# Two transformer layers with ternary and NF4 feed-forward weights

A Trainium2 kernel in raw Bass, and a series of changes to it. Each change is traced through the code, then its result is given.

The kernel runs two layers over four batches: attention with layer normalization, then a feed-forward part with ternary weights in layer 0 and NF4 weights in layer 1. Each engine has its own instruction stream, and hand-placed semaphores order the streams. The NF4 matrix w3 is dequantized in four parts: Pool scales a part in `nraw3`, ScalarE issues 15 relus per part into two `nrel` slots, and VectorE adds each into the single accumulator `nacc` and applies the block scales. ScalarE's `w3_hi` then copies `nacc` to `n3h`, and VectorE's `w3_lo` stores `nacc` minus `n3h` in `n3l`, after which both are transposed into `w3h` and `w3l`. `n3.rel` and `n3.stt` pass the slots between the two engines, and `n3.dq` and `n3.hi` guard `nacc` while the first batch of `ffn1` runs over its 11 values of `j`.

## The inputs

The reference program's inputs, by name, type and shape:

~~~text
L0_attn_x: float32 [4, 512, 512]
L0_attn_Wqkv: float32 [512, 384]
L0_attn_bqkv: float32 [384]
L0_attn_Wo: float32 [128, 512]
L0_attn_bo: float32 [512]
L0_ffn_gate_w: float32 [2048, 512]
L0_ffn_gate_scale: float32 [2048, 1]
L0_ffn_up_w: float32 [2048, 512]
L0_ffn_up_scale: float32 [2048, 1]
L0_ffn_down_w: float32 [512, 2048]
L0_ffn_down_scale: float32 [512, 1]
L1_attn_Wqkv: float32 [512, 384]
L1_attn_bqkv: float32 [384]
L1_attn_Wo: float32 [128, 512]
L1_attn_bo: float32 [512]
L1_ffn_w1: float32 [1376, 512]
L1_ffn_w2: float32 [1376, 512]
L1_ffn_w3: float32 [512, 1376]
~~~

## The kernel

This version passes the check below. Parts that the changes do not touch are left out, as marked.

~~~python
from contextlib import ExitStack
import numpy as np
import concourse.bass as bass
from concourse import mybir
F32 = mybir.dt.float32
F16 = mybir.dt.float16
BF16 = mybir.dt.bfloat16
F8 = mybir.dt.float8e4
I32 = mybir.dt.int32
ALU = mybir.AluOpType
ACT = mybir.ActivationFunctionType
AX = mybir.AxisListType
RMAX = bass.bass_isa.ReduceOp.max
P = 128
B, SEQ, H = 4, 512, 512
D = H // 4
KT = H // P
TT = SEQ // P
F0 = 2048
NT0 = F0 // P
F1 = 1376
NT1 = -(-F1 // P)
LASTROWS = F1 - (NT1 - 1) * P
SCALE = float(D) ** -0.5
EPS = 1e-5
BLK = 64
STRIPE = NT1 * P
SBLK = STRIPE // BLK
NSTR = 2 * KT * NT1 * P // STRIPE
PAIR = 2 * F1
PBLK = PAIR // BLK
NATW = 2 * F1 + 32
XS_BITS = 11
XSCALE = 2.0 ** XS_BITS
WBITS = 13
TINY = 2.0 ** -60
NF4 = np.array([-1.0, -0.6961928009986877, -0.5250730514526367, -0.39491748809814453,
                -0.28444138169288635, -0.18477343022823334, -0.09105003625154495, 0.0,
                0.07958029955625534, 0.16093020141124725, 0.24611230194568634,
                0.33791524171829224, 0.44070982933044434, 0.5626170039176941,
                0.7229568362236023, 1.0], np.float32)
BOUNDS = (NF4[:-1] + NF4[1:]) * np.float32(0.5)
STEPS = NF4[1:] - NF4[:-1]
NB = len(BOUNDS)
BIG = 2.0 ** 60
SHARE_0 = [0, 0, 0, 1, 2, 3, 3, 3, 3]
SHARE = [[0, 1, 2, 1, 2, 2, 1, 3, 3, 0, 0, 0, 0, 0, 0, 0], [0, 0, 0, 0, 0, 0, 0, 0, 0, 0, 2, 2, 3, 3, 3, 2]]
SPLIT = 9
SHARE_A = [(0, 2), (2, 3), (2, 3), (0, 3)]
SHARE_F = [[3, 3, 3, 3, 3, 0, 0, 0, 0, 0, 0], [0, 0, 0, 0, 0, 2, 3, 3, 2, 2, 3]]
def build(nc, io):
    ctx = ExitStack()
    with ctx:
        def sb(name, shape, dt=F32):
            return ctx.enter_context(nc.sbuf_tensor(name, shape, dt))
        def sem(name):
            return ctx.enter_context(nc.semaphore(name))
        def wait(eng, s, n):
            if not isinstance(n, int) or n > 0:
                eng.wait_ge(s, n)
        x_nat = sb("x_nat", [P, B * TT * H])
        xh = sb("xh", [P, KT, B * SEQ], F16)
        xl = sb("xl", [P, KT, B * SEQ], F16)
        reg_t = sb("reg_t", [P, 12288])
        reg_a = sb("reg_a", [P, 11264])
        reg_n = sb("reg_n", [P, 5632 + 2048])
        sring = sb("sring", [P, 2, SEQ])
        wqkv = sb("wqkv", [P, 1536])
        wo = sb("wo", [P, H])
        bo_bc = sb("bo_bc", [P, H])
        sc_bc = sb("sc_bc", [P, H])
        bv_bc = sb("bv_bc", [P, 2, D])
        idf = sb("idf", [P, P])
        idh = sb("idh", [P, P], F16)
        ones = sb("ones", [P, P])
        bcol = sb("bcol", [P, 2, 3])
        bqs = sb("bqs", [P, 2])
        g_sc = sb("g_sc", [P, NT0])
        u_sc = sb("u_sc", [P, NT0])
        g1_sc = sb("g1_sc", [P, NT1])
        u1_sc = sb("u1_sc", [P, NT1])
        tmp16 = sb("tmp16", [P, 26])
        asum = sb("asum", [P, 12])
        asum3 = sb("asum3", [P, 3])
        thr = sb("thr", [P, 3, 2])
# ... lines 86 to 91 left out
        NAM = 2 * KT * NT1 * 2 + 2 * PBLK
# ... lines 93 to 97 left out
        def view(reg, lo, words, dt=F32):
            v = reg[:, lo:lo + words]
            return v if dt == F32 else v.bitcast(dt)
        tg = view(reg_t, 0, 4096, F16).rearrange("p (k f) -> p k f", k=KT)
        tu = view(reg_t, 4096, 4096, F16).rearrange("p (k f) -> p k f", k=KT)
# ... lines 103 to 125 left out
        def attn_bufs(reg, at):
            return dict(qT=view(reg, at, 512), kT=view(reg, at + 512, 512), v=view(reg, at + 1024, 512),
                        oT=view(reg, at + 1536, 512),
                        pr=view(reg, at + 2048, 2048).rearrange("p (t k) -> p t k", t=TT),
                        pT=view(reg, at + 4096, 2048).rearrange("p (t q) -> p t q", t=TT))
        diag3 = view(reg_t, 11776, 2 * P)
        nraw3 = [nraw, wqkv[:, 0:STRIPE]]
        am3 = [nraw, view(reg_n, 2816, STRIPE)]
        ytmp = view(reg_n, 0, TT * H)
        tq3_groups = [(t, r, s0, ns) for t in range(2) for r in range(2) for s0, ns in ((0, 8), (8, NT1 - 8))]
        bufs = [attn_bufs(reg_a, 0), attn_bufs(reg_t, 5632)]
        def tq3_bank(i, part):
            return ((y_ps, bank[0:4])[i // 4])[(2 * i + part) % 4]
        bank = [ctx.enter_context(nc.psum_tensor(f"bank{i}", [P, 512], F32)) for i in range(8)]
        bank16 = [t[:, :].bitcast(F16) for t in bank]
# ... lines 141 to 151 left out
        s_w1 = sem("s_w1")
        s_nraw = sem("s_nraw")
        s_raw3 = [sem("s_raw30"), sem("s_raw31")]
        s_out = sem("s_out")
        p_init = sem("p_init")
# ... lines 157 to 211 left out
            def __init__(self, tag):
                self.xn = sem(tag + "_xn")
                self.rel = sem(tag + "_rel")
                self.stt = sem(tag + "_stt")
                self.dq = sem(tag + "_dq")
                self.hi = sem(tag + "_hi")
                self.lo = sem(tag + "_lo")
                self.tq_mm = sem(tag + "_tq_mm")
                self.tq_a = sem(tag + "_tq_a")
                self.tq_d = sem(tag + "_tq_d")
# ... lines 222 to 224 left out
        n3 = QuantSems("n3")
        stream = ([("sum", m, c) for m in range(3) for c in range(4)]
                  + [("tern", 0, c) for c in range(4)] + [("amax", 0, c) for c in range(2)]
                  + [("tern", 1, c) for c in range(4)] + [("amax", 0, 2), ("amax", 0, 3), ("amax", 1, 0)]
                  + [("tern", 2, c) for c in range(4)] + [("amax", 1, c) for c in range(1, 4)])
        def chunk_user(n):
            return {"sum": a_sum, "tern": v_tern, "amax": v_raw}[stream[n][0]]
        def used_count(n):
            return sum(stream[i][0] == stream[n][0] for i in range(n + 1))
        w3_part = [(t, half, half * SBLK, SBLK if half == 0 else PBLK - SBLK) for t in range(2) for half in range(2)]
        def chunk_src(kind, m, c):
            if kind == "amax":
                return io["w12n"][4 * m + c], STRIPE
            return io["tern"][m][c], 2048
        def tern_dst(m, c):
            return (tg, tu)[m][:, c, :] if m < 2 else td[:, 4 * c:4 * c + 4, :].rearrange("p k f -> p (k f)")
        def tern_mode(m):
            return {"saturate": False} if m == 2 else {}
        def chunk_wait(eng, n):
            eng.wait_ge(s_raw[n % 2], 16 * (n // 2 + 1))
        block = ctx.enter_context(nc.Block())
        @block.sync
        def _(sp):
# ... lines 248 to 256 left out
            def load_x(b):
                sp.dma_start(x_nat[:, b * TT * H:(b + 1) * TT * H].rearrange("p (t f) -> p t f", t=TT),
                             io["xn"][b]).then_inc(s_xn[b], 16)
# ... lines 260 to 276 left out
            def load_stripe(s):
                src = io["w12n"][s] if isinstance(s, int) else \
                    io["w12n"][bass.ds(s, 1), :, :].rearrange("a p f -> p (a f)")
                sp.dma_start(nraw, src).then_inc(s_nraw, 16)
            def copy_x(b):
                sp.wait_ge(ff[0].ln, b + 1)
                o = b * (TT * H)
                dst = x_nat[:, o:o + TT * H] if isinstance(b, int) else x_nat[:, bass.ds(o, TT * H)]
                sp.dma_start(dst, xs).then_inc(ff[0].xcp, 16)
            n_last = len(stream) - 1
            sp.wait_ge(v_raw, used_count(n_last))
            load_stripe(0)
            sp.wait_ge(nf.rel, NB)
            load_stripe(1)
            with sp.Fori(1, B) as b:
                sp.wait_ge(nf.rel, b * (2 * NB))
                load_stripe(b * 2)
                copy_x(b - 1)
                sp.wait_ge(nf.rel, b * (2 * NB) + NB)
                load_stripe(b * 2 + 1)
            def load_w3(c, dst, done):
                t, _, b0, nb = w3_part[c]
                sp.dma_start(dst[:, 0:nb * BLK], io["w3n"][t][:, b0 * BLK:(b0 + nb) * BLK]).then_inc(done, 16)
            sp.wait_ge(nf.rel, NSTR * NB)
            load_w3(2, am3[0], s_am3[0])
            sp.wait_ge(nf.dq, NSTR)
            load_w3(1, am3[1], s_am3[1])
            copy_x(B - 1)
            sp.wait_ge(v_am3, 2)
            load_w3(3, am3[1], s_am3[1])
            load_w3(0, am3[0], s_am3[0])
            for c in range(1, len(w3_part)):
                if c == 1:
                    sp.wait_ge(at[1].v_mm, B)
                else:
                    sp.wait_ge(n3.rel, (c - 1) * NB)
                load_w3(c, nraw3[c % 2], s_raw3[c % 2])
            with sp.Fori(0, B) as b:
                sp.wait_ge(ff[1].ln, b + 1)
                sp.dma_start(io["out"][bass.ds(b, 1), :, :, :].rearrange("a p t f -> p (a t) f"),
                             x_nat[:, bass.ds(b * (TT * H), TT * H)].rearrange("p (t f) -> p t f", t=TT)
                             ).then_inc(s_out, 16)
            sp.wait_ge(s_out, 16 * B)
        @block.gpsimd
        def _(pool):
            pool.memset(idf[:, :], 0.0).then_inc(p_init, 1)
            pool.memset(ones[:, :], 1.0).then_inc(p_init, 1)
            pool.wait_ge(p_init, 2)
            pool.affine_select(out=idf[:, :], in_=idf[:, :], compare_op=ALU.not_equal, fill=1.0, base=0,
                               pattern=[[-1, P]], channel_multiplier=1).then_inc(p_init, 1)
            pool.wait_ge(p_init, 3)
            pool.tensor_copy(idh[:, :], idf[:, :]).then_inc(p_init, 1)
            pool.wait_ge(v_init, 1)
            pool.partition_all_reduce(fac[:, 1:2], fac[:, 0:1], P, RMAX).then_inc(p_red, 1)
            def add_bo(l, b):
                a = at[l]
                for t in range(TT):
                    v = x_nat[:, (b * TT + t) * H:(b * TT + t + 1) * H]
                    pool.tensor_tensor(v, v, bo_bc[:, :], ALU.add).then_inc(a.xb, 1)
            pool.wait_ge(s_const, 16 * 7)
            for b in range(B):
                pool.wait_ge(s_xn[b], 16)
                add_bo(0, b)
            pool.wait_ge(v_wmax, 1)
            pool.partition_all_reduce(fac[:, 5:6], fac[:, 4:5], P, RMAX).then_inc(p_red, 1)
            def lo0(n, j):
                f = ff[0]
                pool.wait_ge(f.hi, n + 1)
                pool.tensor_tensor(lring[:, j % 4, :], sring[:, j % 2, :], hring[:, j % 4, :],
                                   ALU.subtract).then_inc(f.lo, 1)
            def norm_stripe(s):
                pool.wait_ge(s_nraw, 16 * (s + 1))
                v = nraw.rearrange("p (b c) -> p b c", c=BLK)
                r = rc[:, bass.ds(s * SBLK, SBLK)].unsqueeze(2).to_broadcast([P, SBLK, BLK])
                pool.tensor_tensor(v, v, r, ALU.mult).then_inc(nf.xn, 1)
            def add_x(b):
                f = ff[0]
                pool.wait_ge(f.y_rd, 4 * b + 4)
                for t in range(TT):
                    off = (b * TT + t) * H
                    xn = x_nat[:, bass.ds(off, H)] if not isinstance(b, int) else x_nat[:, off:off + H]
                    tile = xs[:, t * H:(t + 1) * H]
                    m = pool.tensor_tensor(tile, tile, xn, ALU.add)
                m.then_inc(f.xb, 1)
            def body(b, first):
                for j in range(NT0):
                    lo0(b * NT0 + j, j)
                    if j == (2 if first else 0):
                        if first:
                            pool.wait_ge(v_rc, 1)
                        norm_stripe(2 * b)
                    if j == SPLIT:
                        norm_stripe(2 * b + 1)
                    if j == 1 and not first:
                        add_x(b - 1)
            body(0, True)
            with pool.Fori(1, B) as b:
                body(b, False)
            add_x(B - 1)
            pool.wait_ge(v_init, 4)
            pool.partition_all_reduce(fac[:, 9:10], fac[:, 8:9], P, RMAX).then_inc(p_red, 1)
            def norm_w3(c):
                t, half, b0, nb = w3_part[c]
                if c == 0:
                    pool.wait_ge(v_rc, 2)
                else:
                    pool.wait_ge(s_raw3[c % 2], 16 * ((c + 1) // 2))
                v = nraw3[c % 2][:, 0:nb * BLK].rearrange("p (b c) -> p b c", c=BLK)
                k0 = 8 * SBLK + t * PBLK + b0
                r = rc[:, k0:k0 + nb].unsqueeze(2).to_broadcast([P, nb, BLK])
                pool.tensor_tensor(v, v, r, ALU.mult).then_inc(n3.xn, 1)
            pool.wait_ge(s_w1, 32)
            for b in range(B):
                pool.wait_ge(ff[0].xcp, 16 * (b + 1))
                pool.wait_ge(ff[0].xlo, 4 * (b + 1))
                add_bo(1, b)
                if b == 0:
                    norm_w3(0)
                if b == B - 1:
                    norm_w3(1)
            def body1(b, first):
                f = ff[1]
                for j in range(NT1):
                    n = b * NT1 + j
                    pool.wait_ge(f.hi, n + 1)
                    pool.tensor_tensor(hl1[:, j, :], sring[:, j % 2, :],
                                       hh1[:, j, :], ALU.subtract).then_inc(f.lo, 1)
                    if first:
                        if j == 0:
                            norm_w3(2)
                        if j == 6:
                            norm_w3(3)
            body1(0, True)
            with pool.Fori(1, B) as b:
                body1(b, False)
        @block.scalar
        def _(act):
            def load_xT(b):
                act.dma_start(xT, io["xT"][b]).then_inc(s_xT, 16)
            load_xT(0)
            act.wait_ge(v_init, 2)
            def sum_abs(m):
                for c in range(4):
                    n = stream.index(("sum", m, c))
                    chunk_wait(act, n)
                    act.activation(raw2[n % 2], raw2[n % 2], ACT.Abs,
                                   accum_out=asum[:, 4 * m + c:4 * m + c + 1]).then_inc(a_sum, 1)
            def compare(m, c):
                n = stream.index(("tern", m, c))
                chunk_wait(act, n)
                act.wait_ge(v_misc, 2)
                i = 4 * m + c
                wait(act, v_tern, i - 1)
                act.activation(below[i % 2], raw2[n % 2], ACT.Relu, scale=BIG, bias=thr[:, m, 1:2])
                act.drain()
                act.activation(below[i % 2], below[i % 2], ACT.Exp, scale=-BIG).then_inc(a_neg, 1)
            def q_evac(l, b):
                a, u = at[l], bufs[l]
                act.wait_ge(a.q_mm, b + 1)
                sc = SCALE if l == 0 else fac[:, 7:8]
                act.activation(u["qT"], q_ps[:, :], ACT.Identity, bias=bqs[:, l:l + 1], scale=sc).then_inc(a.q_sb, 1)
            def x_hi(a, kt, src, b):
                act.activation(xh[:, kt, bass.ds(b * SEQ, SEQ)] if not isinstance(b, int) else
                               xh[:, kt, b * SEQ:(b + 1) * SEQ], src[:, :], ACT.Copy, scale=XSCALE).then_inc(a.xhi, 1)
# ... lines 441 to 484 left out
            def last_x_hi(a):
                for kt in range(KT):
                    act.wait_ge(a.xt_mm, 4 * (B - 1) + kt + 1)
                    x_hi(a, kt, roll[kt], B - 1)
            def relus_w3(c, k0, n):
                w = w3_part[c][3] * BLK
                for k in range(k0, k0 + n):
                    if k == 0:
                        act.wait_ge(n3.xn, c + 1)
                    m = c * NB + k
                    if m >= 2:
                        act.wait_ge(n3.stt, m - 1)
                    act.activation(nrel[m % 2][:, 0:w], nraw3[c % 2][:, 0:w], ACT.Relu, scale=BIG,
                                   bias=-BIG * float(BOUNDS[k])).then_inc(n3.rel, 1)
            def relu_a(b, i):
                k0 = sum(sum(p) for p in SHARE_A[:b]) + sum(SHARE_A[b][:i])
                relus_w3(0, k0, SHARE_A[b][i])
            def w3_hi(c):
                t, half, b0, nb = w3_part[c]
                w = nb * BLK
                act.wait_ge(n3.dq, c + 1)
                if half == 0:
                    wait(act, n3.tq_mm, 8 * t)
                act.activation(n3h[:, half * STRIPE:half * STRIPE + w], nacc[:, 0:w], ACT.Copy).then_inc(n3.hi, 1)
            def w3_tq_hi(i):
                t, r, s0, ns = tq3_groups[i]
                act.wait_ge(n3.tq_mm, 2 * i + 1)
                act.activation(w3h[:, s0:s0 + ns, (2 * t + r) * P:(2 * t + r + 1) * P],
                               tq3_bank(i, 0)[:, :].bitcast(F16)[:, 0:ns * P].rearrange(
                                   "p (s f) -> p s f", f=P), ACT.Copy).then_inc(n3.tq_a, 1)
            def ffn0():
                f = ff[0]
                def tq_hi(s, j):
                    e = (j + 1) % 2
                    for i, (pb, s0, ns) in enumerate(((g_ps[e], 0, 8), (g_ps[1 - e], 8, 3))):
                        act.wait_ge(f.tq_mm, 4 * s + (1, 3)[i])
                        act.activation(w12h[:, bass.ds(s * NT1 + s0, ns), :],
                                       pb[:, :].bitcast(F16)[:, 0:ns * P].rearrange("p (s f) -> p s f", f=P),
                                       ACT.Copy).then_inc(nf.tq_a, 1)
                def body(b, first):
                    for j in range(NT0):
                        n = b * NT0 + j
                        half = int(j >= SPLIT)
                        s = 2 * b + half
                        act.wait_ge(f.g_mm, n + 1)
                        wait(act, f.lo, n - 1 if not first or j >= 2 else 0)
                        act.activation(sring[:, j % 2, :], g_ps[j % 2][:, :], ACT.Silu,
                                       scale=g_sc[:, j:j + 1]).then_inc(f.silu, 1)
                        share = SHARE_0 if first and half == 0 else SHARE[half]
                        k0 = sum(share[:j])
                        for k in range(k0, k0 + share[j]):
                            if k == 0:
                                act.wait_ge(nf.xn, s + 1)
                            m = s * NB + k
                            if not (first and half == 0 and k < 2):
                                act.wait_ge(nf.stt, m - 1)
                            act.activation(nrel[(k + half) % 2], nraw, ACT.Relu, scale=BIG,
                                           bias=-BIG * float(BOUNDS[k])).then_inc(nf.rel, 1)
                        act.wait_ge(f.h, n + 1)
                        wait(act, f.d_mm, n - 3 if not first or j >= 4 else 0)
                        act.activation(hring[:, j % 4, :], sring[:, j % 2, :], ACT.Copy).then_inc(f.hi, 1)
                        if first and j == 1:
                            last_x_hi(at[0])
                        if j == SPLIT or (j == 0 and not first):
                            sd = s - 1
                            act.wait_ge(nf.dq, sd + 1)
                            wait(act, f.tq_mm, 4 * sd if not (first and j == SPLIT) else 0)
                            act.activation(nhi, nacc, ACT.Copy).then_inc(nf.hi, 1)
                        if j == 2 and not first:
                            tq_hi(2 * b - 1, j)
                        if j == SPLIT + 2:
                            tq_hi(2 * b, j)
                        if j == 6 and not first:
                            for kt, pb in enumerate((g_ps[1], u_ps[1], g_ps[0], u_ps[0])):
                                act.wait_ge(f.xt_mm, 4 * (b - 1) + kt + 1)
                                x_hi(f, kt, pb, b - 1)
                body(0, True)
                with act.Fori(1, B) as b:
                    body(b, False)
                act.wait_ge(nf.dq, NSTR)
                act.wait_ge(f.tq_mm, 4 * (NSTR - 1))
                act.activation(nhi, nacc, ACT.Copy).then_inc(nf.hi, 1)
                tq_hi(NSTR - 1, NT0 - 1)
            def ffn1():
                f = ff[1]
                def body(b, first):
                    for j in range(NT1):
                        n = b * NT1 + j
                        act.wait_ge(f.g_mm, n + 1)
                        if not first or j >= 2:
                            act.wait_ge(f.lo, n - 1 if j else n)
                        act.activation(sring[:, j % 2, :], g_ps[j % 2][:, :], ACT.Silu,
                                       scale=g1_sc[:, j:j + 1]).then_inc(f.silu, 1)
                        act.wait_ge(f.h, n + 1)
                        act.activation(hh1[:, j, :], sring[:, j % 2, :], ACT.Copy).then_inc(f.hi, 1)
                        if first and j == 1:
                            last_x_hi(at[1])
                        if first:
                            if j in (0, 5):
                                w3_hi(j // 5)
                            for c in (1, 2):
                                relus_w3(c, sum(SHARE_F[c - 1][:j]), SHARE_F[c - 1][j])
                            if j in (8, 9):
                                w3_tq_hi(2 * (j - 8))
                                w3_tq_hi(2 * (j - 8) + 1)
                    if first:
                        relus_w3(2, sum(SHARE_F[1]), NB - sum(SHARE_F[1]))
                        w3_hi(2)
                        relus_w3(3, 0, NB)
                        w3_hi(3)
                        for i in range(4, 8):
                            w3_tq_hi(i)
                body(0, True)
                with act.Fori(1, B) as b:
                    body(b, False)
            attention(0)
            ffn0()
            attention(1)
            ffn1()
        @block.tensor
        def _(pe):
            def operands(l, b):
                if l == 0:
                    return [(wqkv[:, :].rearrange("p (k f) -> p k f", k=KT), xT, 0)]
                wh = wq_h.rearrange("p (k f) -> p k f", k=KT)
                wl = wq_l.rearrange("p (k f) -> p k f", k=KT)
                return [(wh, xh, b * SEQ), (wh, xl, b * SEQ), (wl, xh, b * SEQ)]
            def project_qk(l, b):
                a = at[l]
                if l == 0:
                    pe.wait_ge(s_xT, 16 * (b + 1))
                else:
                    pe.wait_ge(ff[0].xlo, 4 * (b + 1))
                passes = operands(l, b)
                np_ = KT * len(passes)
                for part, (ps, mm, used) in enumerate(((q_ps, a.q_mm, a.q_sb), (k_ps, a.k_mm, a.k_sb))):
                    wait(pe, used, b)
# ... lines 622 to 641 left out
            def transpose_x(src, done, banks, kts):
                for kt in kts:
                    for t in range(TT):
                        m = pe.transpose(banks[kt][:, t * P:(t + 1) * P], src[:, t * H + kt * P:t * H + (kt + 1) * P],
                                         idf[:, :])
                    m.then_inc(done, 1)
# ... lines 648 to 704 left out
            def last_transpose_x(a, y_rd):
                pe.wait_ge(y_rd, 4 * B)
                pe.wait_ge(a.ln, B)
                transpose_x(x_nat[:, (B - 1) * TT * H:B * TT * H], a.xt_mm, roll, range(KT))
            def ffn0():
                f = ff[0]
                def down(n, j):
                    pe.wait_ge(f.lo, n + 1)
                    pe.ldweights(hring[:, j % 4, 0:P], tile_position=(0, 0))
                    pe.wait_ge(v_tern, 12)
                    for part, ring in enumerate((hring, lring)):
                        for t in range(TT):
                            m = pe.matmul(y_ps[t][:, :], ring[:, j % 4, t * P:(t + 1) * P], td[:, j, :],
                                          start=(j == 0 and part == 0), stop=(j == NT0 - 1 and part == 1))
                    m.then_inc(f.d_mm, 1)
# ... lines 720 to 777 left out
                for j in (NT0 - 2, NT0 - 1):
                    down((B - 1) * NT0 + j, j)
                tq(NSTR - 1, NT0 - 1, B * NT0 - 1, True)
            def ffn1():
                f = ff[1]
# ... lines 783 to 848 left out
            ffn0()
            pe.wait_ge(nf.tq_a, 2 * NSTR)
            pe.wait_ge(nf.tq_d, 2 * NSTR)
            pe.wait_ge(s_w1, 32)
            attention(1)
            ffn1()
        @block.vector
        def _(dve):
            TS, TTo, STT = dve.tensor_scalar, dve.tensor_tensor, dve.scalar_tensor_tensor
            def pow2_of(out, src):
                TS(out, src, TINY, None, ALU.max)
                dve.drain()
                o = out.bitcast(I32)
                TS(o, o, 0x7F800000, None, ALU.bitwise_and)
                dve.drain()
            def inverse_pow2(out, p2, bits):
                m = TS(out.bitcast(I32), p2.bitcast(I32), -1.0, float((254 + bits) << 23), ALU.mult, ALU.add)
                dve.drain()
                return m
            def tern(m, c):
                n = stream.index(("tern", m, c))
                chunk_wait(dve, n)
                i = 4 * m + c
                dve.wait_ge(a_neg, i + 1)
                STT(out=tern_dst(m, c), in0=raw2[n % 2], scalar=thr[:, m, 0:1], in1=below[i % 2], op0=ALU.is_ge,
                    op1=ALU.subtract, **tern_mode(m)).then_inc(v_tern, 1)
            def absmax(m, c):
                n = stream.index(("amax", m, c))
                chunk_wait(dve, n)
                k0 = (4 * m + c) * SBLK
                dve.tensor_reduce(am[:, k0:k0 + SBLK], raw2[n % 2][:, 0:STRIPE].rearrange("p (b c) -> p b c", c=BLK),
                                  AX.X, ALU.max, apply_absolute_value=True).then_inc(v_raw, 1)
            def sums():
                dve.wait_ge(a_sum, 12)
                dve.tensor_reduce(asum3[:, :], asum[:, :].rearrange("p (m c) -> p m c", c=4), AX.X,
                                  ALU.add).then_inc(v_misc, 1)
            def thresholds():
                dve.wait_ge(t_misc, 1)
                TS(thr[:, :, 0], misc_ps[:, 0:3], 1.0 / (F0 * H), -float(np.float32(0.7)), ALU.mult, ALU.mult)
                dve.drain()
                TS(thr[:, :, 1], thr[:, :, 0], BIG, None, ALU.mult).then_inc(v_misc, 1)
                dve.drain()
            def ln_stats(src):
                for t in range(TT):
                    dve.bn_stats(stats[:, t, :], src(t))
                dve.drain()
                for t in range(TT):
                    dve.bn_aggr(mv[:, t, :], stats[:, t, :])
                dve.drain()
# ... lines 898 to 912 left out
            def ln_apply(src, dst, done):
                for t in range(TT):
                    m = TS(dst(t), src(t), mv[:, t, 0:1], nv[:, 1, t:t + 1], ALU.subtract, ALU.mult)
                m.then_inc(done, 1)
            def layernorm(src, dst, done):
                ln_stats(src)
                ln_rsqrt()
                ln_apply(src, dst, done)
            def x_lo(a, kt, src, b):
                c = slice(b * SEQ, (b + 1) * SEQ) if isinstance(b, int) else bass.ds(b * SEQ, SEQ)
                STT(out=xl[:, kt, c], in0=src[:, :], scalar=XSCALE, in1=xh[:, kt, c], op0=ALU.mult,
                    op1=ALU.subtract).then_inc(a.xlo, 1)
            def attention(l):
                a, u = at[l], bufs[l]
                def k_evac(b):
                    dve.wait_ge(a.k_mm, b + 1)
                    if l == 0:
                        TS(u["kT"], k_ps[:, :], bcol[:, 0, 1:2], None, ALU.add).then_inc(a.k_sb, 1)
                    else:
                        TS(u["kT"], k_ps[:, :], fac[:, 6:7], bcol[:, 1, 1:2], ALU.mult, ALU.add).then_inc(a.k_sb, 1)
# ... lines 933 to 943 left out
                def tile(b):
                    return lambda t: x_nat[:, (b * TT + t) * H:(b * TT + t + 1) * H]
                k_evac(0)
                v_evac(0)
# ... lines 948 to 1008 left out
            def last_x_lo(a):
                for kt in range(KT):
                    dve.wait_ge(a.xhi, 4 * (B - 1) + kt + 1)
                    x_lo(a, kt, roll[kt], B - 1)
            def stt(ph, k, w, slot, m):
                dve.wait_ge(ph.rel, m + 1)
                if k == 0:
                    TS(nacc[:, 0:w], nrel[slot][:, 0:w], float(STEPS[0]), float(NF4[0]), ALU.min,
                       ALU.add).then_inc(ph.stt, 1)
                else:
                    STT(out=nacc[:, 0:w], in0=nrel[slot][:, 0:w], scalar=float(STEPS[k]), in1=nacc[:, 0:w],
                        op0=ALU.min, op1=ALU.add).then_inc(ph.stt, 1)
                dve.drain()
            def dequant(ph, scales, nb):
                v = nacc[:, 0:nb * BLK].rearrange("p (b c) -> p b c", c=BLK)
                TTo(v, v, scales.unsqueeze(2).to_broadcast([P, nb, BLK]), ALU.mult).then_inc(ph.dq, 1)
            def ffn0():
                f = ff[0]
                def nf_lo(s):
                    dve.wait_ge(nf.hi, s + 1)
                    TTo(nlo, nacc, nhi, ALU.subtract).then_inc(nf.lo, 1)
                    dve.drain()
                def tq_lo(s, j):
                    e = (j + 1) % 2
                    for i, (pb, s0, ns) in enumerate(((u_ps[e], 0, 8), (u_ps[1 - e], 8, 3))):
                        dve.wait_ge(f.tq_mm, 4 * s + (2, 4)[i])
                        dve.tensor_copy(w12l[:, bass.ds(s * NT1 + s0, ns), :],
                                        pb[:, :].bitcast(F16)[:, 0:ns * P].rearrange("p (s f) -> p s f", f=P)
                                        ).then_inc(nf.tq_d, 1)
                def tile_of(t):
                    return xs[:, t * H:(t + 1) * H]
                def scale_y(b):
                    dve.wait_ge(f.d_mm, NT0 * (b + 1))
                    for t in range(TT):
                        TTo(tile_of(t), y_ps[t][:, :], sc_bc[:, :], ALU.mult).then_inc(f.y_rd, 1)
                def body(b, first):
                    for j in range(NT0):
# ... lines 1046 to 1073 left out
                        elif j == 10:
                            split_wqkv1()
                        share = SHARE_0 if first and half == 0 else SHARE[half]
                        k0 = sum(share[:j])
                        for k in range(k0, k0 + share[j]):
                            stt(nf, k, STRIPE, (k + half) % 2, s * NB + k)
                        if j == 9 and not first:
                            dve.wait_ge(f.xcp, b * 16)
# ... lines 1082 to 1094 left out
                with dve.Fori(1, B) as b:
                    body(b, False)
                nf_lo(NSTR - 1)
                scale_y(B - 1)
                tq_lo(NSTR - 1, NT0 - 1)
            def steps_w3(c, k0, n):
                w = w3_part[c][3] * BLK
                for k in range(k0, k0 + n):
                    stt(n3, k, w, (c * NB + k) % 2, c * NB + k)
            def steps_a(b, i):
                k0 = sum(sum(p) for p in SHARE_A[:b]) + sum(SHARE_A[b][:i])
                steps_w3(0, k0, SHARE_A[b][i])
            def w3_dequant(c):
                t, _, b0, nb = w3_part[c]
                k0 = 8 * SBLK + t * PBLK + b0
                dequant(n3, am[:, k0:k0 + nb], nb)
            def w3_lo(c):
                _, half, _, nb = w3_part[c]
                w, cs = nb * BLK, half * STRIPE
                dve.wait_ge(n3.hi, c + 1)
                TTo(n3l[:, cs:cs + w], nacc[:, 0:w], n3h[:, cs:cs + w], ALU.subtract).then_inc(n3.lo, 1)
                dve.drain()
            def w3_tq_lo(i):
                t, r, s0, ns = tq3_groups[i]
                dve.wait_ge(n3.tq_mm, 2 * i + 2)
                dve.tensor_copy(w3l[:, s0:s0 + ns, (2 * t + r) * P:(2 * t + r + 1) * P],
                                tq3_bank(i, 1)[:, :].bitcast(F16)[:, 0:ns * P].rearrange(
                                    "p (s f) -> p s f", f=P)).then_inc(n3.tq_d, 1)
            def ffn1():
                f = ff[1]
                def out_view(v):
                    return v.rearrange("q (t p r) -> q t r p", t=2, r=2)
                def residual(b):
                    dve.wait_ge(f.d_mm, NT1 * (b + 1))
                    off0 = b * (TT * H)
                    def xv(t):
                        o = off0 + t * H
                        return x_nat[:, o:o + H] if isinstance(o, int) else x_nat[:, bass.ds(o, H)]
                    for t in range(TT):
                        tmp = ytmp[:, t * H:(t + 1) * H]
                        TTo(tmp, y_ps[t][:, :], sc_bc[:, :], ALU.mult).then_inc(f.y_rd, 1)
                    dve.drain()
                    for t in range(TT):
                        tmp = ytmp[:, t * H:(t + 1) * H].rearrange("q (t r p) -> q t r p", t=2, r=2)
                        TTo(out_view(xv(t)), tmp, out_view(xv(t)), ALU.add)
                    dve.drain()
                    layernorm(xv, xv, f.ln)
                    dve.drain()
                def body(b, first):
                    for j in range(NT1):
                        n = b * NT1 + j
                        dve.wait_ge(f.u_mm, n + 1)
                        dve.wait_ge(f.silu, n + 1)
                        STT(out=sring[:, j % 2, :], in0=u_ps[j % 2][:, :], scalar=u1_sc[:, j:j + 1],
                            in1=sring[:, j % 2, :], op0=ALU.mult, op1=ALU.mult).then_inc(f.h, 1)
                        if first and j == 1:
                            last_x_lo(at[1])
                        if j == 1 and not first:
                            residual(b - 1)
                        if first:
                            if j in (0, 5):
                                w3_lo(j // 5)
                            for c in (1, 2):
                                steps_w3(c, sum(SHARE_F[c - 1][:j]), SHARE_F[c - 1][j])
                            if j == 4:
                                w3_dequant(1)
                            if j in (8, 9):
                                w3_tq_lo(2 * (j - 8))
                                w3_tq_lo(2 * (j - 8) + 1)
                    if first:
                        steps_w3(2, sum(SHARE_F[1]), NB - sum(SHARE_F[1]))
                        w3_dequant(2)
                        w3_lo(2)
                        steps_w3(3, 0, NB)
                        w3_dequant(3)
                        w3_lo(3)
                        for i in range(4, 8):
                            w3_tq_lo(i)
                body(0, True)
                with dve.Fori(1, B) as b:
                    body(b, False)
                residual(B - 1)
            def split_wqkv1():
                dve.wait_ge(p_red, 2)
                pow2_of(fac[:, 6:7], fac[:, 5:6])
                inverse_pow2(fac[:, 7:8], fac[:, 6:7], WBITS)
                dve.wait_ge(at[0].v_mm, B)
                TS(wraw1, wraw1, fac[:, 7:8], None, ALU.mult)
                dve.drain()
                dve.tensor_copy(wq_h, wraw1)
                dve.drain()
                TTo(wq_l, wraw1, wq_h, ALU.subtract)
                TS(fac[:, 6:7], fac[:, 6:7], 2.0 ** -(WBITS + XS_BITS), None, ALU.mult)
                dve.drain()
                TS(fac[:, 7:8], fac[:, 6:7], SCALE, None, ALU.mult)
            def block_scales(c0, nr, nb, r0):
                v, n = am[:, c0:c0 + nr * nb], nr * nb
                TS(rc[:, c0:c0 + n], v, 1e-38, None, ALU.max)
                v = v.rearrange("p (r b) -> p r b", b=nb)
                dve.tensor_reduce(tmp16[:, r0:r0 + nr], v, AX.X, ALU.max)
                dve.drain()
                dve.reciprocal(rc[:, c0:c0 + n], rc[:, c0:c0 + n])
                pow2_of(rp2[:, r0:r0 + nr], tmp16[:, r0:r0 + nr])
                inverse_pow2(rinvp2[:, r0:r0 + nr], rp2[:, r0:r0 + nr], WBITS)
                TTo(v, v, rinvp2[:, r0:r0 + nr].unsqueeze(2).to_broadcast([P, nr, nb]), ALU.mult).then_inc(v_rc, 1)
                dve.drain()
            def w12_scales():
                block_scales(0, 2 * NT1, 8, 0)
                TTo(tmp16[:, 0:NT1], rp2[:, 0:NT1], rp2[:, NT1:2 * NT1], ALU.mult)
                dve.drain()
                dve.tensor_reduce(fac[:, 8:9], tmp16[:, 0:NT1], AX.X, ALU.max).then_inc(v_init, 1)
                dve.drain()
            def w3_scales():
                for slot, c in ((1, 1), (0, 2), (1, 3), (0, 0)):
                    t, _, b0, nb = w3_part[c]
                    dve.wait_ge(s_am3[slot], 16 * (1 if c in (1, 2) else 2))
                    k0 = 8 * SBLK + t * PBLK + b0
                    dve.tensor_reduce(am[:, k0:k0 + nb], am3[slot][:, 0:nb * BLK].rearrange("p (b c) -> p b c", c=BLK),
                                      AX.X, ALU.max, apply_absolute_value=True).then_inc(v_am3, 1)
                dve.drain()
# ... lines 1215 to 1223 left out
            def w3_diag():
                for t in range(2):
                    m = TS(diag3[:, t * P:(t + 1) * P], idf[:, :], rp2[:, 22 + t:23 + t], None, ALU.mult)
                m.then_inc(v_diag, 1)
            def scales_to_rows():
                dve.wait_ge(t_misc, 2)
                src = misc_ps[:, 0:2 * P].rearrange("p (t f) -> p t f", t=2)
                dst = sc_bc[:, :].rearrange("p (t r f) -> p t r f", t=2, r=2)
                for r in range(2):
                    m = dve.tensor_copy(dst[:, :, r, :], src)
                m.then_inc(v_sc1, 1)
# ... lines 1235 to 1255 left out
            ffn1()
    return nc
def kernel(**inputs):
    import numpy as _np
# ... lines 1260 to 1266 left out
    def nat_tiles(w):
        t = _np.pad(w, pad).reshape(NT1, P, H).transpose(1, 0, 2).reshape(P, 4, STRIPE)
        return t.transpose(1, 0, 2)
    arrays = {
        "x_nat_in": c(x.reshape(B, TT, P, H).transpose(0, 2, 1, 3)),
# ... lines 1272 to 1288 left out
    ap = {n: nc.dram_tensor(n, a.shape, _mybir.dt.from_np(a.dtype), kind="ExternalInput").ap()
          for n, a in arrays.items()}
    out = nc.dram_tensor("out", (B, P, TT, H), F32, kind="ExternalOutput").ap()
    def rows(v):
        return v.unsqueeze(0).to_broadcast([P, v.shape[0]])
    io = {
        "xn": [ap["x_nat_in"][b] for b in range(B)], "xT": [ap["x_T_in"][b] for b in range(B)],
# ... lines 1296 to 1305 left out
    got = r.results[0]["out"]
    return c(got.transpose(0, 2, 1, 3)).reshape(B, SEQ, H)
~~~

## The check

Each version is built for the chip and then run in the instruction-level simulator with its race detector on. The run must end, and the outputs must be finite and agree with the reference within bounds. A version can fail by a data race (a PSUM bank conflict among them), a semaphore race, a deadlock, NaN or inf, wrong values, a read of memory that it has not written, or a refusal by the build. The simulator fills memory that was never written with NaN and refuses most reads of bytes that still belong to an earlier tile.

## Change 1, to the kernel above

~~~diff
--- before.py
+++ after.py
@@ -48,6 +48,9 @@
 SPLIT = 9
 SHARE_A = [(0, 2), (2, 3), (2, 3), (0, 3)]
 SHARE_F = [[3, 3, 3, 3, 3, 0, 0, 0, 0, 0, 0], [0, 0, 0, 0, 0, 2, 3, 3, 2, 2, 3]]
+def relus_by(share, j):
+    n = sum(share[:j + 1])
+    return min(NB, n + 1) if n else 0
 def build(nc, io):
     ctx = ExitStack()
     with ctx:
@@ -583,7 +586,8 @@
                             if j in (0, 5):
                                 w3_hi(j // 5)
                             for c in (1, 2):
-                                relus_w3(c, sum(SHARE_F[c - 1][:j]), SHARE_F[c - 1][j])
+                                k0, k1 = relus_by(SHARE_F[c - 1], j - 1), relus_by(SHARE_F[c - 1], j)
+                                relus_w3(c, k0, k1 - k0)
                             if j in (8, 9):
                                 w3_tq_hi(2 * (j - 8))
                                 w3_tq_hi(2 * (j - 8) + 1)
~~~

A helper `relus_by` makes ScalarE issue the `relus_w3` steps of parts 1 and 2 in `ffn1` one step ahead of the tally in `SHARE_F`. Two things are to be checked: whether each early relu's wait on `n3.stt` is met by steps VectorE reaches without needing later ScalarE work, and whether `relus_by` issues every `k` exactly once, agreeing with the `relus_w3(2, ...)` call after the loop.

Relu m = c * NB + k waits for `n3.stt` >= m - 1, that is for step m - 2, the last reader of `nrel[m % 2]`. At j = 0 ScalarE issues m = 15 to 18, and relu 18 waits for step 16. VectorE runs steps 15 to 17 at j = 0. Step 16 needs `n3.rel` >= 17, which relu 16 gives, and the `w3_lo(0)` before it needs `w3_hi(0)`; both stand ahead of relu 18. At j = 5 relu 32 waits for step 30, which stands behind `w3_lo(1)`, and that needs `w3_hi(1)`, issued before the relus. Each extra relu therefore waits for the last step but one of the same iteration, never for later ScalarE work.

`relus_by(share, -1)` sums an empty slice and returns 0. Part 1 reaches 4, 7, 10, 13, 15 at j = 0 to 4 and stays there. Part 2 is 0 through j = 4, then 3, 6, 9, 11, 13, 15. Each start is the previous end, so k = 0 to 14 come once each. The call after the loop starts at 15 with a count of 0.

Verdict: it passes the check.

Result: the version passed the check.

## Change 2, to the kernel above

~~~diff
--- before.py
+++ after.py
@@ -580,10 +580,12 @@
                         if first and j == 1:
                             last_x_hi(at[1])
                         if first:
-                            if j in (0, 5):
-                                w3_hi(j // 5)
+                            if j == 0:
+                                w3_hi(0)
                             for c in (1, 2):
                                 relus_w3(c, sum(SHARE_F[c - 1][:j]), SHARE_F[c - 1][j])
+                            if j == 5:
+                                w3_hi(1)
                             if j in (8, 9):
                                 w3_tq_hi(2 * (j - 8))
                                 w3_tq_hi(2 * (j - 8) + 1)
~~~

On ScalarE in `ffn1`, `w3_hi(1)` at `j == 5` moves from before the `relus_w3` calls of that iteration to after them. Two things are to be checked: whether `nacc` still holds the dequantized part 1 when the later `w3_hi(1)` reads it, and whether the relus now ahead of it can finish without waiting for anything that follows `n3.hi`.

`w3_hi(1)` waits for `n3.dq` >= 2, given by `w3_dequant(1)` on VectorE at j = 4, and copies `nacc`. The next writer of `nacc` is step 30, k = 0 of part 2. At j = 5 VectorE reaches it only behind `w3_lo(1)`, whose first instruction waits for `n3.hi` >= 2; `w3_hi(0)` gives 1 and `w3_hi(1)` gives 2. The Trainium skill's page "PSUM — Partial Sum Buffer" states that VectorE's queue is strict FIFO and that an increment attached to an engine instruction fires on completion. Step 30 therefore follows the finished copy. The two relus now ahead read `nraw3[0]` and write `nrel`, so `nacc` is untouched.

`SHARE_F[1][5]` is 2, so those relus are m = 30 and 31. They wait for `n3.stt` >= 29 and >= 30, met by steps 28 and 29 at j = 4. Relu 30 also waits for `n3.xn` >= 3, given by Pool's `norm_w3(2)` at its j = 0, whose load SP issues after `n3.rel` >= 15. None of these stands behind the second `n3.hi`. The first relu to need step 30 is 32, at j = 6.

Verdict: it passes the check.

Result: the version passed the check.

## Change 3, on top of change 2

~~~diff
--- before.py
+++ after.py
@@ -1154,12 +1154,14 @@
                         if j == 1 and not first:
                             residual(b - 1)
                         if first:
-                            if j in (0, 5):
-                                w3_lo(j // 5)
+                            if j == 0:
+                                w3_lo(0)
                             for c in (1, 2):
                                 steps_w3(c, sum(SHARE_F[c - 1][:j]), SHARE_F[c - 1][j])
                             if j == 4:
                                 w3_dequant(1)
+                            if j == 5:
+                                w3_lo(1)
                             if j in (8, 9):
                                 w3_tq_lo(2 * (j - 8))
                                 w3_tq_lo(2 * (j - 8) + 1)
~~~

On VectorE in `ffn1`, `w3_lo(1)` at `j == 5` moves from before the `steps_w3` calls of that iteration to after them. Two things are to be checked: whether the `n3.rel` waits of those steps are met without VectorE first running `w3_lo(1)`, and whether `nacc` still holds the dequantized part 1 when `w3_hi(1)` and `w3_lo(1)` read it.

In the version it starts from, ScalarE at j = 5 issues relus 30 and 31 and then `w3_hi(1)`. Step 30 waits for `n3.rel` >= 31, which relu 30 gives. Relu 31 waits for `n3.stt` >= 30, which step 29 gave at j = 4, and step 31 waits for `n3.rel` >= 32. None of these waits needs `w3_lo(1)`, so VectorE runs both steps and no deadlock arises.

`w3_hi(1)` reads `nacc[:, 0:1344]` after `n3.dq` >= 2. Step 30 has k = 0, and its `TS` writes `nacc[:, 0:1408]`. Its wait orders it after relu 30 and what precedes that, while the copy stands behind relu 31. The wait for `n3.hi` >= 2 is inside `w3_lo(1)`, which VectorE now reaches only after the step. The write of `nacc` and ScalarE's read of it have no order between them, which is a data race on the accumulator.

A second fault follows: even after a completed copy, `w3_lo(1)` would subtract `n3h` from part 2's partial sum and store a wrong `n3l`. Step 30's write comes earlier in VectorE's stream, so the race is met first.

Verdict: it fails with a data race.

Result: the version failed with a data race.

~~~text
RaceCondition: Single-core race (core 0)
WRITE(reg_n) without proper synchronization with prior op READ(reg_n) which is Activation instruction #470, but this WRITE is only synchronized with Activation instructions through #468.
Prior Instruction I-1500 : ACT Activation wait:S[n3_dq]>=2 out=[dt.float16@reg_n_set+9856:[[15360, 128], [1, 1344]]] in=[dt.float32@reg_n_set+1408:[[7680, 128], [1, 1344]], 0, 1, 0] func=ActivationFunctionType.Copy  update:S[n3_hi]++1
[cut]
~~~

## Change 4, on top of change 1

~~~diff
--- before.py
+++ after.py
@@ -586,8 +586,7 @@
                             if j in (0, 5):
                                 w3_hi(j // 5)
                             for c in (1, 2):
-                                k0, k1 = relus_by(SHARE_F[c - 1], j - 1), relus_by(SHARE_F[c - 1], j)
-                                relus_w3(c, k0, k1 - k0)
+                                relus_w3(c, sum(SHARE_F[c - 1][:j]), SHARE_F[c - 1][j])
                             if j in (8, 9):
                                 w3_tq_hi(2 * (j - 8))
                                 w3_tq_hi(2 * (j - 8) + 1)
~~~

The ScalarE loop of `ffn1` goes back to calling `relus_w3` with the start and count taken from `SHARE_F`, and `relus_by` stays defined at the top. Two things are to be checked: whether ScalarE's relus and VectorE's `steps_w3` cover the same `k` in each iteration and in the tail, and whether nothing else depends on `relus_by` or on the dropped `k0` and `k1`.

`relus_w3` on ScalarE and `steps_w3` on VectorE now take the same start, `sum(SHARE_F[c - 1][:j])`, and the same count, `SHARE_F[c - 1][j]`. Part 1 gets 3 per iteration at j = 0 to 4. Part 2 gets 2, 3, 3, 2, 2, 3 at j = 5 to 10. Each row sums to 15. After the loop both engines take part 2 from 15 with a count of 0, then all 15 of part 3.

Step m needs `n3.rel` >= m + 1, from the relu of its own iteration. Relu m needs step m - 2, the last reader of its slot. At j = 1, relus 18, 19 and 20 wait for steps 16, 17 and 18; step 18 needs relu 18, issued two places before relu 20, and the `last_x_lo` ahead of it needs `last_x_hi`, which ScalarE issues before these relus. At j = 5, relus 30 and 31 wait for steps 28 and 29, both from j = 4.

The dropped line was where `k0` and `k1` were set, and the call they fed is replaced. The `k0` in `relu_a` and in `norm_w3` are locals of those functions. `relus_by` stays defined, so its name resolves, and defining it emits no instruction.

Verdict: it passes the check.

Result: the version passed the check.

## Change 5, on top of change 2

~~~diff
--- before.py
+++ after.py
@@ -310,7 +310,7 @@
                     sp.wait_ge(at[1].v_mm, B)
                 else:
                     sp.wait_ge(n3.rel, (c - 1) * NB)
-                load_w3(c, nraw3[c % 2], s_raw3[c % 2])
+                load_w3(c, nraw3[c % 2], s_nraw)
             with sp.Fori(0, B) as b:
                 sp.wait_ge(ff[1].ln, b + 1)
                 sp.dma_start(io["out"][bass.ds(b, 1), :, :, :].rearrange("a p t f -> p (a t) f"),
@@ -380,7 +380,7 @@
                 if c == 0:
                     pool.wait_ge(v_rc, 2)
                 else:
-                    pool.wait_ge(s_raw3[c % 2], 16 * ((c + 1) // 2))
+                    pool.wait_ge(s_nraw, 16 * (NSTR + c))
                 v = nraw3[c % 2][:, 0:nb * BLK].rearrange("p (b c) -> p b c", c=BLK)
                 k0 = 8 * SBLK + t * PBLK + b0
                 r = rc[:, k0:k0 + nb].unsqueeze(2).to_broadcast([P, nb, BLK])
@@ -1154,12 +1154,14 @@
                         if j == 1 and not first:
                             residual(b - 1)
                         if first:
-                            if j in (0, 5):
-                                w3_lo(j // 5)
+                            if j == 0:
+                                w3_lo(0)
                             for c in (1, 2):
                                 steps_w3(c, sum(SHARE_F[c - 1][:j]), SHARE_F[c - 1][j])
                             if j == 4:
                                 w3_dequant(1)
+                            if j == 5:
+                                w3_lo(1)
                             if j in (8, 9):
                                 w3_tq_lo(2 * (j - 8))
                                 w3_tq_lo(2 * (j - 8) + 1)
~~~

The loads of w3 parts 1 to 3 now signal `s_nraw`, `norm_w3` waits for `16 * (NSTR + c)` there, and VectorE's `w3_lo(1)` moves after the `steps_w3` calls at `j == 5`. Two things are to be checked: whether each `s_nraw` count can be reached only once the awaited load has landed, and whether `nacc` still holds dequantized part 1 when `w3_hi(1)` and `w3_lo(1)` read it.

NSTR = 2 * 4 * 11 * 128 // 1408 = 8, so the stripes leave `s_nraw` at 128 and the three loads take it to 144, 160 and 176. Pool's `norm_w3(1)` waits for 144. SP issues part 2's load after `n3.rel` >= 15, which is part 0's relus; those wait for `n3.xn` >= 1 and for `n3.stt`, and `norm_w3(1)` supplies neither. Loads 1 and 2 can be in flight together. The Trainium skill's page "DMA: Bandwidth & Descriptors" says a DMA's 16 increments come from engines that finish independently, and that two DMAs sharing a semaphore can fill a count between them. Eight from each make 144 with part 1 incomplete in `nraw3[1]`: a semaphore race. Part 3's load, after `n3.rel` >= 30, does not have this fault against the wait for 160: relu 29 stands behind the silu of j = 4, whose wait for `f.lo` >= 3 Pool meets only after its wait for 160.

A second fault is in `nacc`. At j = 5 the wait of step 30 is met by relu 30, and the step overwrites `nacc` with no order against `w3_hi(1)`. It comes later: relu 30 needs `n3.xn` >= 3 from `norm_w3(2)`, whose wait for 160 Pool reaches only after `norm_w3(1)`.

Verdict: it fails with a semaphore race.

Result: the version failed with a semaphore race.

~~~text
SemaphoreRace: SP (I-185) increments semaphore 111:s_nraw from 144 to 160 and is not ordered after Pool (I-457)'s wait for it >= 144, which can be met by SP (I-183) (incremented it to 144) and also by this update: on hardware the wait may pass after either.
~~~
